# A change to a kernel

A Trainium2 kernel in raw Bass. Each change is traced through the code before it is run; then its result is given, and at the end why.

## The inputs

From the reference program:

~~~python
kernel_name = 'mk_gnn_preln_d4_gnn_r16_e433c6'
~~~

The reference program's inputs, by name, type and shape:

~~~text
x: float32 [6250, 32]
src: int32 [106250]
dst: int32 [106250]
edge_weight: float32 [106250]
L0_gnn_Wq: float32 [32, 32]
L0_gnn_Wk: float32 [32, 32]
L0_gnn_Wv: float32 [32, 32]
L0_gnn_Wo: float32 [32, 32]
L1_gnn_W1: float32 [32, 64]
L1_gnn_b1: float32 [64]
L1_gnn_g1w: float32 [64]
L1_gnn_g1b: float32 [64]
L1_gnn_g1a: float32 [64]
L1_gnn_W2: float32 [64, 64]
L1_gnn_b2: float32 [64]
L1_gnn_g2w: float32 [64]
L1_gnn_g2b: float32 [64]
L1_gnn_g2a: float32 [64]
L1_gnn_W3: float32 [64, 64]
L1_gnn_b3: float32 [64]
L1_gnn_g3w: float32 [64]
L1_gnn_g3b: float32 [64]
L1_gnn_g3a: float32 [64]
L1_gnn_W4: float32 [64, 64]
L1_gnn_b4: float32 [64]
L1_gnn_g4w: float32 [64]
L1_gnn_g4b: float32 [64]
L1_gnn_g4a: float32 [64]
L1_gnn_W5: float32 [64, 32]
L1_gnn_b5: float32 [32]
L1_gnn_g5w: float32 [32]
L1_gnn_g5b: float32 [32]
L1_gnn_g5a: float32 [32]
L2_gnn_W_fc: float32 [64, 32]
L2_gnn_W_attn: float32 [1, 128]
L2_gnn_W_encK: float32 [64, 64]
L2_gnn_b_encK: float32 [64]
L2_gnn_W_p1: float32 [64, 64]
L2_gnn_b_p1: float32 [64]
L2_gnn_W_p2: float32 [64, 64]
L2_gnn_b_p2: float32 [64]
L2_gnn_K_w0: float32 [64, 64]
L2_gnn_K_b0: float32 [64]
L2_gnn_K_w1: float32 [64, 64]
L2_gnn_K_b1: float32 [64]
L2_gnn_K_w2: float32 [64, 64]
L2_gnn_K_b2: float32 [64]
L2_gnn_U_w0: float32 [64, 64]
L2_gnn_U_b0: float32 [64]
L2_gnn_U_w1: float32 [64, 64]
L2_gnn_U_b1: float32 [64]
L2_gnn_U_w2: float32 [64, 64]
L2_gnn_U_b2: float32 [64]
L2_gnn_D: float32 [32, 32]
L3_gnn_W: float32 [64, 32]
L3_gnn_b: float32 [32]
~~~

## The kernel

This version passes the check below. Parts that the changes do not touch are left out, as marked.

~~~python
from contextlib import ExitStack
import concourse.bass as bass
from concourse import mybir
F32, I32, BF16, F16 = mybir.dt.float32, mybir.dt.int32, mybir.dt.bfloat16, mybir.dt.float16
ALU, ACT, AX = mybir.AluOpType, mybir.ActivationFunctionType, mybir.AxisListType
P = 128
N = 6250
NT = 50
NR = P * NT
NS = 49
ALIAS = NS * P
E = 106250
# ... lines 13 to 15 left out
CJ = 32
# ... lines 17 to 19 left out
HEADS, DH = 4, 8
# ... lines 21 to 42 left out
def weight_places():
    at, out = 0, {}
    for k, (name, _, _, rows, cols) in enumerate(weight_plan()):
        out[name] = (at, (P // rows) * cols)
        at += (P // rows) * cols if k < 7 else cols
# ... lines 48 to 59 left out
def build(nc, x_in, src_in, dst_in, src_t_in, w_in, weights_in, vectors_in, out):
    ctx = ExitStack()
    with ctx:
# ... lines 63 to 68 left out
        S = Semaphores()
# ... lines 70 to 138 left out
        ps = ctx.enter_context(nc.psum_tensor("ps", [P, 8 * 512], F32))
        bank = [ps[:, k * 512:(k + 1) * 512] for k in range(8)]
        psT, psO, psB, psD = ([bank[2 * k + b] for b in range(2)] for k in range(4))
        def rows(buf, f, n=CJ):
            return buf[:, 0:n * f].rearrange("p (j f) -> p j f", f=f)
# ... lines 144 to 155 left out
        def turned(buf, f, at=0):
            return buf[:, at * CJ:(at + f) * CJ].rearrange("p (f j) -> p j f", f=f)
# ... lines 158 to 269 left out
        UXP, UM = ([region(a + b * 4096, 4096) for b in range(2)] for a in (4096, 12288))
        UT, UHB = region(24576, 2048), region(26624, 2048)
        UG2 = [region(a, 2048) for a in (28672, 41188)]
        packB = [region(30720 + b * 512, 512) for b in range(2)]
        UDR = [region(37092 + b * 2048, 2048) for b in range(2)]
        MASKS = [bank[4 + b][:, 0:16 * CJ] for b in range(2)]
        DTURN = [bank[6], bank[7]]
# ... lines 277 to 306 left out
        UG = CJ // 8
# ... lines 308 to 362 left out
        def w_of(name, copy, rows_in, cols_out):
            a = WAT[name][0] + copy * cols_out
            return weights[copy * rows_in:(copy + 1) * rows_in, a:a + cols_out]
        def product_pe(pe, name, weight, source):
# ... lines 367 to 369 left out
            for i in range(len(todo) + 1):
                if i < len(todo):
                    if k + i >= 2:
                        pe.wait_ge(S["turned_copied"], k + i - 1)
                    for g in range(todo[i][1]):
                        at = (todo[i][0] + g) * P
                        last = pe.transpose(psT[(k + i) % 2][:, g * P:(g + 1) * P], source[:, at:at + P], ident[:])
                    last.then_inc(S["turned"], 1)
                if i >= 1:
# ... lines 379 to 382 left out
                    for g in range(n):
                        last = pe.matmul(psO[h % 2][:, g * width:(g + 1) * width], packT[h % 2][:, g * P:(g + 1) * P],
                                         weight, start=True, stop=True, skip_group_check=True)
                    last.then_inc(S["product"], 1)
        def product_act(act, name):
            k = FIRST[name]
            for i, (_, n) in enumerate(batches(name)):
                act.wait_ge(S["turned"], k + i + 1)
                if k + i >= 2:
                    act.wait_ge(S["product"], k + i - 1)
                act.copy(packT[(k + i) % 2][:, 0:n * P], psT[(k + i) % 2][:, 0:n * P]).then_inc(S["turned_copied"], 1)
        def product_dve(dve, name, take_out, cols_out):
            k, per = FIRST[name], P // DEPTH[name]
            for i, (g, n) in enumerate(batches(name)):
                dve.wait_ge(S["product"], k + i + 1)
                got = psO[(k + i) % 2][:, 0:n * per * cols_out].rearrange("p (t f) -> p t f", f=cols_out)
# ... lines 399 to 406 left out
        def joins_dve(dve, o, first, last, bank_of):
# ... lines 408 to 420 left out
            dve.tensor_tensor(o.ends[:, 7:8], o.ends[:, 7:8], o.ends[:, 3:4], ALU.is_gt)
# ... lines 422 to 427 left out
        def runs_dve(dve, o):
# ... lines 429 to 432 left out
            dve.tensor_scalar(has, o.count[:], 0.0, None, ALU.is_gt)
# ... lines 434 to 506 left out
        def prepare_act(act, name, o, it, b, spread, mask, n, source=None):
            act.wait_ge(S["scanned"], it * 2 + (SCANNED[name] + b + 1))
            same = cols(o.same, it, b)
            act.copy(by_feature(mask, n)[:, :, 1:CJ], same[:, 1:CJ].unsqueeze(1).broadcast_to([P, n, CJ - 1]))
            last = act.copy(m0[:], same[:, 0:1])
            if source is not None:
                act.wait_ge(S[f"loaded{b}"], it * LOADS[name] + (LOADED[name] + LOADS[name]))
                last = act.copy(by_feature(spread[0], spread[1]), source[:, 0:CJ * spread[1]].rearrange("p (j f) -> p f j", f=spread[1]))
            last.then_inc(S["prepared"], 1)
        def finish_act(act, name, it, b, f, table, scanned, to):
            act.wait_ge(S["scanned"], it * 2 + (SCANNED[name] + b + 2))
            act.copy(rows(to, f), turned(scanned, f))
            act.drain()
            act.dma_start(chunk(table, it, b), rows(to, f)).then_inc(S[f"stored{b}"], 16)
# ... lines 521 to 614 left out
        def layer_pe(pe, name, weight, rows_in, source, came=None, after=None):
            for k in range(8):
# ... lines 617 to 619 left out
                for h in range(2):
                    copy = h if rows_in == 64 else 2 * h + k // 4
                    at = 400 * (k if rows_in == 64 else k % 4)
                    a = slice(copy * rows_in, (copy + 1) * rows_in)
                    last = pe.matmul(bank[k][64 * h:64 * h + 64, 0:400], weight(copy), source[a, at:at + 400],
# ... lines 625 to 821 left out
        def weigh_act(act, name, own):
# ... lines 823 to 825 left out
            for k, used, b, _, phase, t, h in pieces(name, (0, 1)):
# ... lines 827 to 835 left out
                last = act.activation(expo[b], tanh[b], ACT.Exp, scale=0.5, bias=half[:])
                if not squared_late(b):
                    last = act.activation(tanh[b], tanh[b], ACT.Square)
# ... lines 839 to 889 left out
        def ahead_act(act):
            act.wait_ge(S["crossed"], TURN["umlp"] + 1)
            base = 4 * NS
            for i, j, phase, t, h in ahead():
# ... lines 894 to 899 left out
                act.activation(AHEAD_EXP, tanh, ACT.Exp, scale=0.5, bias=half[:]).then_inc(S["weights_made"], 1)
                act.wait_ge(S["weighed"], base + 2 * i)
                act.activation(AHEAD_SQUARE, tanh, ACT.Square).then_inc(S["weights_made"], 1)
# ... lines 903 to 1141 left out
        def rank_act(act):
            with act.Fori(0, IT) as it:
                for k in range(16):
                    act.wait_ge(S["rank_tallied"], it * 16 + (k + 1))
                    act.wait_ge(S["rank_looked"], it * 16 + (k + 1))
                    act.copy(snap[k % 2], bank[4][:, 0:GROUP * NT]).then_inc(S["rank_kept"], 1)
# ... lines 1148 to 1169 left out
        def merge_dve(dve, p, k):
# ... lines 1171 to 1174 left out
            dve.tensor_tensor(swap, ka, kb, ALU.is_gt)
# ... lines 1176 to 1299 left out
        def norm_act(act, layer, fm, relu=True):
# ... lines 1301 to 1303 left out
            act.activation(fm, fm, ACT.Relu if relu else ACT.Identity, scale=norm_cols[:, 6:7],
# ... lines 1305 to 1308 left out
        def scores_ends_dve(dve):
            top, both, shifts = sums[:, 0:4], sums[:, 4:8], sums[:, 8:20]
            scale = lambda i: over(sums[:, 20 + 4 * i:24 + 4 * i], DH + 1)
# ... lines 1312 to 1333 left out
            dve.tensor_tensor(heads(carry[:, LEFT]), heads(carry[:, LEFT]), scale(0), ALU.mult)
            ready(dve, "carry_scaled")
            dve.wait_ge(S["crossed"], 1)
            dve.tensor_tensor(heads(joined[:, LEFT]), heads(joined[:, LEFT]), scale(1), ALU.mult)
            dve.tensor_tensor(heads(T[:, 0:HK]), heads(bank[3][:, LEFT]), scale(2), ALU.mult)
# ... lines 1339 to 1351 left out
        def _(dve):
# ... lines 1353 to 1366 left out
            dve.tensor_scalar(strict[:], digits[:], part_id[:], None, ALU.is_gt)
# ... lines 1368 to 1452 left out
            for it in range(IT):
                for b in range(2):
# ... lines 1455 to 1463 left out
                    dve.wait_ge(S[f"rows{b}"], it * (16 * CJ) + 16 * CJ)
# ... lines 1465 to 1468 left out
                    dve.tensor_tensor(rows(HB, 32), turned(SPREAD, 32), rows(G[b], 64)[:, :, 0:32], ALU.mult)
# ... lines 1470 to 1496 left out
                    dve.tensor_tensor(left.rearrange("p (h k j) -> p j h k", h=HEADS, k=DH + 1)[:, :, :, 0:DH],
                                      rows(G[b], 64)[:, :, 32:64].rearrange("p j (h d) -> p j h d", d=DH),
# ... lines 1499 to 1523 left out
            dve.tensor_scalar(scalars(3), s0, 0.0, None, ALU.is_gt)
# ... lines 1525 to 1595 left out
            dve.tensor_copy(last_row[0:NT], bank[6][0:NT, 0:P])
            ready(dve, "a_dst_row")
            dve.wait_ge(S["alias_whole"], 16)
            dve.tensor_scalar(joined[:], ident[:], a_dst[:, NS:NT], None, ALU.mult)
            ready(dve, "alias_diag")
            await_shown(dve, "alias_row")
            dve.wait_ge(S["other1"], 16)
            dve.tensor_copy(OTHER["attend"][1][:, HALF - P:HALF], bank[7][:, 0:P])
            ready(dve, "alias_spread")
            hx, qn = nodes(HX, 32), QN.rearrange("p (t f) -> p t f", f=33)
            for phase in PHASES["attend"]:
                weigh_dve(dve, "attend", phase)
                if phase == 1:
                    alias_dve(dve, "attend", 33)
                    dve.wait_ge(S["sorted"], 16 * J)
                numerators_dve(dve, "attend", phase)
                for made, t, got in node_banks(f"attend{phase}0", 33, bank, NT // 2 * phase, NT // 2):
                    dve.wait_ge(S["fm_made"], made)
                    dve.tensor_scalar(rden[:, t], got[:, :, 32], 0.5, None, ALU.max)
                    dve.drain()
                    dve.reciprocal(rden[:, t], rden[:, t])
                    dve.drain()
                    dve.tensor_tensor(hx[:, t, :], got[:, :, 0:32], over(rden[:, t], 32), ALU.mult).then_inc(S["fm_taken"], 1)
                for made, t, got in node_banks(f"attend{phase}1", 33, bank[4:8], NT // 2 * phase, NT // 2):
                    dve.wait_ge(S["fm_made"], made)
                    dve.tensor_copy(qn[:, t, :], got).then_inc(S["fm_taken"], 1)
                if phase == 1:
                    edges_dve(dve)
            ready(dve, "A_in")
            ready(dve, "hx_made")
            split_dve(dve, hx, "hsum", slice(0, NS))
            ready(dve, "hx_split")
            both = KA.rearrange("p (t f) -> p t f", f=P)
            a2 = nodes(A2N, 64)
            def split_a(t, got):
                dve.tensor_copy(a2[:, t, :], got[:, :, 64:P])
                return dve.tensor_tensor(both[:, t, 64:P], got[:, :, 0:64],
                                         A_BIAS.unsqueeze(1).broadcast_to([P, got.shape[1], 64]), ALU.add)
            product_dve(dve, "A", split_a, P)
            ready(dve, "a_made")
            order_s_dve(dve)
            alias_dve(dve, "hsum", 96)
            for i in range(4):
                quarter_dve(dve, "hsum", i)
            dve.wait_ge(S["rows_read"], 16 * 8)
            for k in range(8):
                at = slice(400 * k, 400 * k + 400)
                dve.wait_ge(S["fm_made"], STEP["K0"] + k + 1)
                dve.scalar_tensor_tensor(K0[:, at], K0[:, at], K_COUNT, bank[k][:, 0:400], ALU.mult, ALU.add).then_inc(S["k0_summed"], 1)
            for made, t, got in node_banks("KW", 64, bank):
                dve.wait_ge(S["fm_made"], made)
                dve.tensor_copy(both[:, t, 0:64], got).then_inc(S["fm_taken"], 1)
            ready(dve, "ka_made")
            rest, piece, piece_bf = sums[:, 0:64], sums[:, 64:128], bias_parts[:]
            dve.tensor_copy(rest, vec_rows[:, 64:P])
            dve.memset(sums[:, 128:192], 0.0)
            for k in range(3):
                dve.drain()
                dve.tensor_copy(piece_bf, rest)
                dve.drain()
                dve.tensor_copy(piece, piece_bf)
                dve.drain()
                dve.tensor_tensor(rest, rest, piece, ALU.subtract)
                dve.scalar_tensor_tensor(sums[:, 128:192], piece, ident[:, k:k + 1], sums[:, 128:192], ALU.mult, ALU.add)
            dve.drain()
            dve.tensor_copy(piece_bf, sums[:, 128:192])
            dve.wait_ge(S["spread"], 32 * NT)
            dve.wait_ge(S["first_read"], 32)
            dve.wait_ge(S["k_kept"], 32)
            dve.wait_ge(S["spilled"], 16)
            begin(dve, carry[:], *MASKS, wide=16)
            def spread_step(k):
                dve.wait_ge(S["umlp_masked"], k + 1)
                scan(dve, MASKS[k % 2], UXP[k % 2], P, spread_carry, wide=16, goes_on=firsts[k % 2][:])
                dve.drain()
                for u in range(UG):
                    t = slice(8 * u, 8 * u + 8)
                    dve.tensor_tensor(rows(UT, 64)[:, t, :], turned(UXP[k % 2], 64, 64)[:, t, :], rows(UG2[k % 2], 64)[:, t, :],
                                      ALU.add).then_inc(S["umlp_pre"], 1)
            spread_step(0)
# ... lines 1676 to 1688 stand in the diff
                for u in range(UG):
                    t = slice(8 * u, 8 * u + 8)
# ... lines 1691 to 1697 stand in the diff
                dve.sem_inc(S[f"free{b}"], 1)
                dve.tensor_copy(turned(UM[b], 64, 64), dr)
                dve.drain()
                scan(dve, MASKS[b], UM[b], P, carry, wide=16, goes_on=firsts[b][:]).then_inc(S["scanned"], 1)
                dve.drain()
            join_rows_dve(dve, OS)
            carried_dve(dve, "umlp")
            ahead_dve(dve)
            ends_dve(dve, "umlp", P, bank[7][:, P:2 * P])
            await_ends(dve, "umlp")
            ready(dve, "hd_made")
            for name, fm in (("H", HFM), ("D", DFM1)):
                for k in range(7):
                    dve.wait_ge(S["fm_made"], STEP[name] + k + 1)
                    to, got = by_feature_of(fm, k, 7)
                    dve.tensor_copy(to, got).then_inc(S["fm_taken"], 1)
            dve.wait_ge(S["rows_read"], 16 * 12)
            dve.tensor_scalar(COUNT64S, COUNT64S, vec_cols[:, 28:29], None, ALU.mult)
            dve.drain()
            for k in range(8):
                at = slice(400 * k, 400 * k + 400)
                dve.wait_ge(S["fm_made"], STEP["dK"] + k + 1)
                dve.tensor_tensor(HFM[:, at], bank[k][:, 0:400], COUNT64S[:, at], ALU.add).then_inc(S["fm_taken"], 1)
            for k in range(8):
                at = slice(400 * k, 400 * k + 400)
                dve.wait_ge(S["fm_made"], STEP["dK2"] + k + 1)
                dve.scalar_tensor_tensor(HFM[:, at], K1[:, at], 0.0, bank[k][:, 0:400], ALU.is_gt, ALU.mult).then_inc(S["fm_taken"], 1)
            dve.tensor_tensor(K0, K0, K0, ALU.mult)
            dve.drain()
            dve.tensor_scalar(K0, K0, -1.0, 1.0, ALU.mult, ALU.add)
            dve.drain()
            for k in range(8):
                at = slice(400 * k, 400 * k + 400)
                dve.wait_ge(S["fm_made"], STEP["dK1"] + k + 1)
                dve.tensor_tensor(HFM[:, at], K0[:, at], bank[k][:, 0:400], ALU.mult).then_inc(S["fm_taken"], 1)
            for made, t, got in node_banks("GK", 32, bank):
                dve.wait_ge(S["fm_made"], made)
                dve.tensor_copy(nodes(GK, 32)[:, t, :], got).then_inc(S["fm_taken"], 1)
            ready(dve, "gk_made")
            split_dve(dve, nodes(GK, 32), "dh1", slice(0, NS))
            ready(dve, "gk_split")
            dve.wait_ge(S["alias_whole"], 32)
            split_dve(dve, nodes(GK, 32), "dh1", slice(NS, NT))
            ready(dve, "gk_whole")
            quarter_dve(dve, "dh1", 0)
            begin(dve, carry[:, 0:64], *DMASK)
            def half_turned(k):
                dve.wait_ge(S[f"loaded{k % 2}"], LOADED["dsum"] + LOADS["dsum"] * (k // 2 + 1))
                if k >= 2:
                    dve.wait_ge(S["dsum_out"], k - 1)
                dve.tensor_copy(by_feature(DM[k % 2], 32), rows(DX[k % 2], 64).rearrange("p j f -> p f j")[:, 0:32, :])
            half_turned(0)
            for k in range(2 * IT):
                b = k % 2
                dve.wait_ge(S["prepared"], PREPARED["dsum"] + k + 1)
                dve.drain()
                dve.sem_inc(S[f"free{b}"], 1)
                scan(dve, DMASK[b], DM[b], 64, carry, goes_on=firsts[b][:]).then_inc(S["scanned"], 1)
                if k + 1 < 2 * IT:
                    half_turned(k + 1)
                if k in DH_AT:
                    quarter_dve(dve, "dh1", 1 + DH_AT.index(k))
                dve.drain()
            ready(dve, "dh_made")
            carried_dve(dve, "dsum")
            ends_dve(dve, "dsum", 64, bank[3])
            await_ends(dve, "dsum")
            ready(dve, "dd_made")
            for k in range(7):
                dve.wait_ge(S["fm_made"], STEP["DD"] + k + 1)
                to, got = by_feature_of(DFM2, k, 4)
                dve.tensor_copy(to, got).then_inc(S["fm_taken"], 1)
            dhf = nodes(DHF, 32)
            for made, t, got in node_banks("dhf", 32, bank):
                dve.wait_ge(S["fm_made"], made)
                dve.tensor_copy(dhf[:, t, :], got).then_inc(S["fm_taken"], 1)
            dve.drain()
            c, tmp = scalars(0), nodes(GN, 32)
            dve.wait_ge(S["spilled"], 32)
            b33 = B33.rearrange("p (t f) -> p t f", f=33)
# ... lines 1778 to 1833 left out
            cat = nodes(region(19200, 3200), 64)
            dve.tensor_copy(cat[:, :, 0:32], h)
            dve.tensor_scalar(scalars(4), OD.count[:], 1.0, None, ALU.max)
            dve.drain()
            dve.reciprocal(scalars(4), scalars(4))
            alias_dve(dve, "mean", 96)
            for i in range(4):
                quarter_dve(dve, "mean", i)
            ready(dve, "mean_taken")
            for made, t, got in node_banks("mean", 32, bank):
                dve.wait_ge(S["fm_made"], made)
                dve.tensor_tensor(cat[:, t, 32:64], got, over(scalars(4)[:, t], 32), ALU.mult).then_inc(S["fm_taken"], 1)
            ready(dve, "L3_in")
            last = nodes(region(0, 1600), 32)
            product_dve(dve, "L3", plain(last), 32)
            dve.drain()
            dve.tensor_tensor(last, last, vec_rows[:, P:P + 32].unsqueeze(1).broadcast_to([P, NT, 32]), ALU.add)
            dve.drain()
            dve.scalar_tensor_tensor(last, last, 0.0, x, ALU.max, ALU.add)
            ready(dve, "result")
        @block.scalar
        def _(act):
            for b in range(2):
                act.sem_inc(S[f"stored{b}"], CREDIT)
                act.sem_inc(S[f"d_kept{b}"], CREDIT)
            deviation_act(act, 1)
            product_act(act, "kvq")
            with act.Fori(0, IT) as it:
                for b in range(2):
                    prepare_act(act, "scores", OD, it, b, (XP, 32), MASK, 32, X[b])
                    act.wait_ge(S["soft_shifted"], it * 2 + (b + 1))
                    step, shift = (T[:, i * HEADS * CJ:(i + 1) * HEADS * CJ] for i in (2, 3))
                    act.activation(step, step, ACT.Exp)
                    act.activation(EXPS, shift, ACT.Exp).then_inc(S["soft_exp"], 1)
                    act.wait_ge(S[f"stored{b}"], it * 16 + STORED["scores"])
                    finish_act(act, "scores", it, b, 41, R[41], M, OUT[b])
            await_made(act, "join_shifts")
            act.activation(sums[:, 20:32], sums[:, 8:20], ACT.Exp).then_inc(S["rooted"], 1)
            await_made(act, "degree")
            act.activation(scalars(2), scalars(1), ACT.Sqrt).then_inc(S["rooted"], 1)
            product_act(act, "Wo")
            deviation_act(act, 2)
            rank_act(act)
            for layer in range(1, 6):
                norm_act(act, layer, FM if layer < 5 else FM[:, 0:QUARTER], relu=layer < 5)
            deviation_act(act, 8)
            weigh_act(act, "attend", a_src)
            product_act(act, "A")
            for k in range(8):
                at = slice(400 * k, 400 * k + 400)
                act.wait_ge(S["k0_summed"], k + 1)
                act.activation(K0[:, at], K0[:, at], ACT.Tanh, bias=vec_cols[:, 23:24]).then_inc(S["fm_taken"], 1)
            act.wait_ge(S["tables_kept"], 16 * 3)
            for k in range(8):
                at = slice(400 * k, 400 * k + 400)
                act.wait_ge(S["fm_made"], STEP["K1"] + k + 1)
                act.activation(K1[:, at], bank[k][:, 0:400], ACT.Relu, bias=vec_cols[:, 24:25]).then_inc(S["fm_taken"], 1)
            for k in range(8):
                at = slice(400 * k, 400 * k + 400)
                act.wait_ge(S["fm_made"], STEP["K2"] + k + 1)
                act.activation(K2[:, at], bank[k][:, 0:400], ACT.Identity, bias=vec_cols[:, 25:26]).then_inc(S["fm_taken"], 1)
            step = lambda k: slice(k * CJ, (k + 1) * CJ)
            def source_act(k):
                act.wait_ge(S[f"loaded{k % 2}"], LOADED["umlp"] + LOADS["umlp"] * (k // 2 + 1))
                if k >= 2:
                    act.wait_ge(S["umlp_slope"], UG * (k - 1))
                act.copy(by_feature(UXP[k % 2], P), UX.rearrange("p (j f) -> p f j", f=P)).then_inc(S["prepared"], 1)
            def mask_act(k):
                act.wait_ge(S["scanned"], SCANNED["umlp"] + max(1, k))
                act.copy(by_feature(MASKS[k % 2], 16)[:, :, 1:CJ],
                         OS.same[:, k * CJ + 1:(k + 1) * CJ].unsqueeze(1).broadcast_to([P, 16, CJ - 1]))
                act.copy(firsts[k % 2][:], OS.same[:, k * CJ:k * CJ + 1]).then_inc(S["umlp_masked"], 1)
            def up_act(k):
                for u in range(UG):
                    act.wait_ge(S["umlp_pre"], UG * k + u + 1)
                    piece = UT[:, 512 * u:512 * (u + 1)]
                    act.activation(piece, piece, ACT.Tanh).then_inc(S["umlp_tanh"], 1)
                for u in range(UG):
                    act.wait_ge(S["umlp_turned"], 2 * UG * k + u + 1)
                    act.copy(packT[u % 2][:], psT[u % 2]).then_inc(S["umlp_turned_copied"], 1)
# ... lines 1914 to 1919 stand in the diff
                act.wait_ge(S[f"stored{1 - b}"], STORED["umlp"] + 16 * ((k + 1) // 2))
                act.copy(rows(UOUT, P), turned(UM[b], P))
                act.drain()
                act.dma_start(by_edge(R[P])[:, step(k), :], rows(UOUT, P)).then_inc(S[f"stored{b}"], 16)
            source_act(0)
            mask_act(0)
            source_act(1)
            up_act(0)
            for k in range(2 * IT):
                b = k % 2
                if k + 1 < 2 * IT:
# ... lines 1931 to 1937 stand in the diff
                    up_act(k + 1)
                act.wait_ge(S["umlp_taken"], UG * (k + 1))
                act.dma_start(by_edge(DE)[:, step(k), :], rows(UDR[b], 64)).then_inc(S[f"d_kept{b}"], 16)
                if k + 2 < 2 * IT:
                    source_act(k + 2)
            sums_act(2 * IT - 1)
            ahead_act(act)
            def rows_act(k):
                b = k % 2
                act.wait_ge(S[f"free{b}"], FREE["dsum"] + k // 2 + 1)
                act.dma_start(rows(DX[b], 64), by_edge(XD)[:, step(k), :]).then_inc(S[f"loaded{b}"], 16)
            def before_scan_act(k):
                b = k % 2
                act.wait_ge(S["scanned"], SCANNED["dsum"] + max(1, k))
                act.copy(by_feature(DMASK[b], 32)[:, :, 1:CJ],
                         OD.same[:, k * CJ + 1:(k + 1) * CJ].unsqueeze(1).broadcast_to([P, 32, CJ - 1]))
                act.copy(firsts[b][:], OD.same[:, k * CJ:k * CJ + 1])
                act.wait_ge(S[f"loaded{b}"], LOADED["dsum"] + LOADS["dsum"] * (k // 2 + 1))
                act.copy(by_feature(DM[b], 32, 32), rows(DX[b], 64).rearrange("p j f -> p f j")[:, 32:64, :]).then_inc(S["prepared"], 1)
            def after_scan_act(k):
                b = k % 2
                act.wait_ge(S["scanned"], SCANNED["dsum"] + k + 2)
                act.wait_ge(S[f"stored{b}"], STORED["dsum"] + 16 * (k // 2))
                act.copy(rows(DOUT[b], 64), turned(DM[b], 64)).then_inc(S["dsum_out"], 1)
                act.drain()
                act.dma_start(by_edge(R[64])[:, step(k), :], rows(DOUT[b], 64)).then_inc(S[f"stored{b}"], 16)
            for b in range(STAGES):
                act.wait_ge(S[f"given{b}"], 256 * len(range(b, 52, STAGES)))
            rows_act(0)
            rows_act(1)
            before_scan_act(0)
            before_scan_act(1)
            for k in range(2 * IT):
                if k + 2 < 2 * IT:
                    rows_act(k + 2)
                after_scan_act(k)
                if k + 2 < 2 * IT:
                    before_scan_act(k + 2)
            weigh_act(act, "back", a_dst)
            product_act(act, "D_T")
            deviation_act(act, 9)
            product_act(act, "L3")
        @block.tensor
        def _(pe):
            pe.wait_ge(S["weights"], 16 * 6)
            await_made(pe, "zeros")
            await_made(pe, "digits_made")
            for i in range(13):
                for k in range(2):
                    if i >= 2:
                        pe.wait_ge(S["edges_taken"], 2 * (i - 2) + k + 1)
                    pe.transpose(bank[2 * k + i % 2][:, 0:P], NAT[k][:, i * P:(i + 1) * P], ident[:]).then_inc(S["edges_turned"], 1)
            for h in range(2):
                pe.matmul(bank[4][64 * h:64 * h + 64, 0:29], VROWS, ident[0:29, 0:29], start=True, stop=True, skip_group_check=True)
            for q in range(4):
                pe.matmul(bank[4][32 * q:32 * q + 32, 32:36], VROWS5, ident[0:4, 0:4], start=True, stop=True, skip_group_check=True)
            square = lambda name: w_of(name, 0, 64, 64)
            fc = w_of("fc", 0, 64, 32)
            for k, name in enumerate(("p1_T", "p2_T", "encK_T")):
                last = pe.matmul(bank[5][0:64, 32 * k:32 * k + 32], square(name), fc, start=True, stop=True, skip_group_check=True)
            last.then_inc(S["shown"], 1)
            await_made(pe, "chain_made")
            chain = [CHAIN[0:64, 32 * k:32 * k + 32] for k in range(3)]
            for q in range(4):
                for k, name in enumerate(("U0_T", "U0_T", "K0_T")):
                    pe.matmul(bank[6][32 * q:32 * q + 32, 64 * k:64 * k + 64], chain[k], square(name), start=True, stop=True,
                              skip_group_check=True)
            for h in range(2):
                for k, name in enumerate(("U0_T", "U0_T", "K0_T")):
                    pe.matmul(bank[7][64 * h:64 * h + 64, 32 * k:32 * k + 32], square(name), chain[k], start=True, stop=True,
                              skip_group_check=True)
                pe.matmul(bank[4][64 * h:64 * h + 64, 40:41], square("K0_T"), vec_cols[0:64, 20:21], start=True, stop=True,
                          skip_group_check=True)
            for k in range(2):
                pe.matmul(bank[4][:, 64 + 32 * k:96 + 32 * k], vec_cols[0:64, 18 + k:19 + k].broadcast_to([64, P]), fc, start=True,
                          stop=True, skip_group_check=True)
            pe.matmul(bank[4][:, P:P + 64], sums[0:64, 200:201].broadcast_to([64, P]), square("U0_T"), start=True, stop=True,
                      skip_group_check=True).then_inc(S["shown"], 1)
            joins_pe(pe, OD, psB[0])
            before_pe(pe, OD)
            product_pe(pe, "kvq", weights[:, WAT["kvq"][0]:WAT["kvq"][0] + 384], HN)
            count_pe(pe)
            scores_ends_pe(pe)
            product_pe(pe, "Wo", weights[:, WAT["Wo"][0]:WAT["Wo"][0] + P], ATTN)
            starts_pe(pe)
            rank_pe(pe)
            small_ident = lambda g: ident[32 * g:32 * g + 32, 32 * g:32 * g + 32]
            for layer, f in GCN.items():
                if layer == 1:
                    await_made(pe, "own_made")
                else:
                    pe.wait_ge(S["fm_taken"], STEP[f"nm{layer}"] + (4 if layer == 5 else 7))
                dense_pe(pe, f"gcn{layer}", nodes(OWN, f), f)
                if layer == 1:
                    layer_pe(pe, "W1", lambda c: w_of("L1_W1", c, 32, 64), 32, OWN, came="agg_taken")
                norm_pe(pe, layer, 32 if layer == 5 else 64)
                pe.wait_ge(S["normed"], layer)
                if layer < 5:
                    name, g = f"L1_W{layer + 1}", GCN[layer + 1]
                    to_nodes_pe(pe, f"nm{layer + 1}", FM, 64, g, lambda c: w_of(name, c, 64, g), bank)
            to_nodes_pe(pe, "x2", FM[:, 0:QUARTER], 32, 32, small_ident, bank)
            await_made(pe, "x1_made")
            pe.transpose(bank[6][0:NT, 0:P], a_dst[:], ident[:]).then_inc(S["shown"], 1)
            await_made(pe, "alias_diag")
            pe.matmul(bank[7][:, 0:P], ones[:], joined[:], start=True, stop=True, skip_group_check=True).then_inc(S["shown"], 1)
            await_made(pe, "alias_spread")
            for phase in PHASES["attend"]:
                pe.wait_ge(S["fm_taken"], STEP[f"attend{phase}0"])
                weigh_pe(pe, "attend", X1S.rearrange("p (t f) -> p t f", f=33), phase)
                numerators_pe(pe, "attend", phase)
            product_pe(pe, "A", WA, region(27250, 1664))
            joins_pe(pe, OS, bank[0])
            def hsum_waits(i):
                if i == 0:
                    await_made(pe, "hx_split")
                if i == 1:
                    await_made(pe, "a_made")
                    pe.wait_ge(S["order_built"], 2)
            dense3_pe(pe, "hsum", True, hsum_waits)
            counts_layer_pe(pe, "K0", SUMS3["hsum"])
            layer_pe(pe, "K1", lambda c: w_of("K1_T", c, 64, 64), 64, K0, after="K0")
            layer_pe(pe, "K2", lambda c: w_of("K2_T", c, 64, 64), 64, K1, after="K1")
            to_nodes_pe(pe, "KW", K2, 64, 64, lambda c: w_of("U2", c, 64, 64), bank)
            up, down = WAT["U1_T"][0], WAT["U1"][0]
            pe.wait_ge(S["fm_taken"], STEP["KW"] + 7)
            def turn(n, source, u):
                if n >= 2:
                    pe.wait_ge(S["umlp_turned_copied"], n - 1)
                for i in range(4):
                    last = pe.transpose(psT[u % 2][:, i * P:(i + 1) * P], source[:, (4 * u + i) * P:(4 * u + i + 1) * P], ident[:])
                last.then_inc(S["umlp_turned"], 1)
            def up_pe(k):
                n = 2 * UG * k
                for u in range(UG + 1):
                    if u < UG:
                        pe.wait_ge(S["umlp_tanh"], UG * k + u + 1)
                        turn(n + u, UT, u)
                    if u == 0:
                        continue
# ... lines 2077 to 2082 stand in the diff
                    pe.wait_ge(S["umlp_turned_copied"], n + v + 1)
                    for i in range(4):
                        last = pe.matmul(psO[v % 2][:, i * P:(i + 1) * P], packT[v % 2][:, i * P:(i + 1) * P],
                                         weights[:, up:up + P], start=False, stop=True, skip_group_check=True)
                    last.then_inc(S["umlp_up"], 1)
            def down_pe(k):
                n = 2 * UG * k + UG
                for u in range(UG + 1):
                    if u < UG:
                        pe.wait_ge(S["umlp_slope"], UG * k + u + 1)
                        turn(n + u, UHB, u)
                    if u == 0:
                        continue
                    v = u - 1
                    if UG * k + v >= 2:
                        pe.wait_ge(S["umlp_taken"], UG * k + v - 1)
                    pe.wait_ge(S["umlp_turned_copied"], n + v + 1)
                    for i in range(4):
                        last = pe.matmul(DTURN[v % 2][:, i * P:(i + 1) * P], packB[v % 2][:, i * P:(i + 1) * P],
                                         weights[:, down:down + P], start=True, stop=True)
                    last.then_inc(S["umlp_down"], 1)
            up_pe(0)
            for k in range(2 * IT):
                down_pe(k)
                if k + 1 < 2 * IT:
                    up_pe(k + 1)
            ends_pe(pe, "umlp", OS, P, bank[7][:, P:2 * P])
            await_made(pe, "hd_made")
            hd = HD.rearrange("p (t f) -> p t f", f=P)
            to_features_pe(pe, "H", hd[:, :, 0:64], 7)
            to_features_pe(pe, "D", hd[:, :, 64:P], 7)
            layer_pe(pe, "dK", lambda c: w_of("U2_T", c, 64, 64), 64, HFM)
            layer_pe(pe, "dK2", lambda c: w_of("K2", c, 64, 64), 64, HFM, after="dK")
            layer_pe(pe, "dK1", lambda c: w_of("K1", c, 64, 64), 64, HFM, after="dK2")
            to_nodes_pe(pe, "GK", HFM, 64, 32, lambda c: WG[64 * c:64 * c + 64, :], bank)
            dense3_pe(pe, "dh1", False, lambda i: await_made(pe, "gk_split"))
            ends_pe(pe, "dsum", OD, 64, bank[3])
            await_made(pe, "dd_made")
            to_features_pe(pe, "DD", nodes(DD, 64), 4)
            await_made(pe, "dh_made")
            to_nodes_pe(pe, "dhf", DFM1, 64, 32, lambda c: WD1[64 * c:64 * c + 64, :], bank,
                        more=((DFM2, 64, lambda c: WD2[64 * c:64 * c + 64, :]), (SUMS3["dh1"], 96, lambda c: fold[32][0:96, 0:32])))
            await_made(pe, "b_made")
            for phase in PHASES["back"]:
                pe.wait_ge(S["fm_taken"], STEP[f"back{phase}0"])
                weigh_pe(pe, "back", B33.rearrange("p (t f) -> p t f", f=33), phase)
                numerators_pe(pe, "back", phase)
            product_pe(pe, "D_T", weights[:, WAT["D_T"][0]:WAT["D_T"][0] + P], region(3200, 1664))
            dense3_pe(pe, "mean", True, lambda i: await_made(pe, "h3_split"))
            await_made(pe, "mean_taken")
            to_nodes_pe(pe, "mean", SUMS3["mean"], 96, 32, lambda c: fold[32][0:96, 0:32], bank)
            product_pe(pe, "L3", weights[:, WAT["L3_W"][0]:WAT["L3_W"][0] + 64], region(19200, 3200))
        @block.gpsimd
        def _(pool):
            pool.iota(digits[:], [[1, P]], base=0, channel_multiplier=0, allow_small_or_imprecise_dtypes=True)
            pool.iota(part_id[:], [[0, 1]], base=0, channel_multiplier=1, allow_small_or_imprecise_dtypes=True)
            pool.iota(node_id[:], [[P, NT]], base=0, channel_multiplier=1, allow_small_or_imprecise_dtypes=True)
            pool.iota(FOLD_I[:, 0:1], [[0, 1]], base=0, channel_multiplier=1)
            pool.iota(SEARCHED.bitcast(I32)[:, P:2 * P], [[1, P]], base=0, channel_multiplier=0)
            pool.iota(E_I, [[1, J]], base=0, channel_multiplier=J)
            pool.iota(SDW_I, [[P, J]], base=0, channel_multiplier=1)
            pool.drain()
            pool.sem_inc(S["iotas"], 1)
            search_pool(pool, OD)
            pool.wait_ge(S["order_built"], 1)
            pool.wait_ge(S["filled"], 16 * FILLS)
            await_made(pool, "kvq_made")
            for t in range(NT):
                put(pool, XQ, OD.start[:, t:t + 1], Q[:, t * 32:(t + 1) * 32]).then_inc(S["spread"], 16)
            pool.wait_ge(S["tables_kept"], 16 * 2)
            fetch(pool, spread_carry[:, 0:32], TB["q"], OD.first[:]).then_inc(S["first_read"], 16)
            join_end_pool(pool, OD)
            with pool.Fori(0, IT) as it:
                for b in range(2):
                    pool.wait_ge(S[f"fed{b}"], it * 16 + 16)
                    pool.sem_inc(S["paced"], 1)
                    for j in range(CJ):
                        fetch(pool, G[b][:, j * 64:(j + 1) * 64], TB["kv"], idx[b][:, j:j + 1]).then_inc(S[f"rows{b}"], 16)
            ends_pool(pool, "scores", OD, 41, ENDS41)
            await_made(pool, "w_cells_made")
# ... lines 2163 to 2219 left out
        def _(sp):
# ... lines 2221 to 2258 left out
            for step in range(2 * IT):
# ... lines 2260 to 2263 left out
                sp.dma_start(rows(X[b], 32), by_edge(XQ)[:, at, :]).then_inc(S[f"loaded{b}"], 16)
# ... lines 2265 to 2322 left out
            for step in range(2 * IT):
# ... lines 2324 to 2327 left out
                sp.dma_start(rows(UX, P), by_edge(XK)[:, at, :]).then_inc(S[f"loaded{b}"], 16)
                for c in (2 * step, 2 * step + 1):
                    sp.wait_ge(S[f"staged_kept{c % STAGES}"], 16 * (c // STAGES + 1))
                sp.dma_start(rows(UG2[b], 64), by_edge(A2E)[:, at, :]).then_inc(S[f"loaded{b}"], 16)
# ... lines 2332 to 2363 left out
def kernel(**inputs):
# ... lines 2365 to 2375 left out
    for name, source, transposed, rows, cols in weight_plan():
        parts = [np.asarray(inputs[s]) for s in (source if isinstance(source, tuple) else (source,))]
        w = np.concatenate([p.T if transposed else p for p in parts], axis=1)
        for i in range(P // rows):
            at = places[name][0] + i * cols
            weights[i * rows:(i + 1) * rows, at:at + cols] = w
# ... lines 2382 to 2397 left out
~~~

## The check

Each version is built for the chip and then run in the instruction-level simulator with its race detector on. The run must end, and the outputs must be finite and agree with the reference within bounds. A version can fail by a data race, a semaphore race, a deadlock, NaN or inf, wrong values, a read of memory that it has not written, or a refusal by the build. The simulator fills memory that was never written with NaN and refuses most reads of bytes that still belong to an earlier tile.

## Change 1, to the kernel above

~~~diff
--- before.py
+++ after.py
@@ -1676,13 +1676,11 @@
             for k in range(2 * IT):
                 b = k % 2
                 slope, hb, dr = rows(UG2[b], 64), rows(UHB, 64), rows(UDR[b], 64)
-                dve.wait_ge(S["umlp_tanh"], UG * (k + 1))
-                dve.scalar_tensor_tensor(slope, rows(UT, 64), -1.0, rows(UT, 64), ALU.mult, ALU.mult)
                 for u in range(UG):
                     t = slice(8 * u, 8 * u + 8)
                     dve.wait_ge(S["umlp_relu"], UG * k + u + 1)
-                    dve.scalar_tensor_tensor(hb[:, t, :], turned(UM[b], 64)[:, t, :], 0.0, turned(UXP[b], 64)[:, t, :], ALU.is_gt,
-                                             ALU.mult).then_inc(S["umlp_slope"], 1)
+                    dve.scalar_tensor_tensor(hb[:, t, :], psO[u % 2].rearrange("p (j f) -> p j f", f=64), 0.0,
+                                             turned(UXP[b], 64)[:, t, :], ALU.is_gt, ALU.mult).then_inc(S["umlp_slope"], 1)
                 dve.drain()
                 if k + 1 < 2 * IT:
                     spread_step(k + 1)
@@ -1691,7 +1689,7 @@
                     dve.wait_ge(S["umlp_down"], UG * k + u + 1)
                     if u == 0:
                         dve.wait_ge(S[f"d_kept{b}"], CREDIT + 16 * (k // 2))
-                    last = dve.scalar_tensor_tensor(dr[:, t, :], slope[:, t, :], 1.0, DTURN[u % 2].rearrange("p (j f) -> p j f", f=64),
+                    last = dve.scalar_tensor_tensor(dr[:, t, :], slope[:, t, :], -1.0, DTURN[u % 2].rearrange("p (j f) -> p j f", f=64),
                                                     ALU.add, ALU.mult)
                     last.then_inc(S["umlp_taken"], 1)
                 dve.drain()
@@ -1914,6 +1912,7 @@
                     act.wait_ge(S["umlp_up"], UG * k + u + 1)
                     act.activation(turned(UM[k % 2], 64)[:, 8 * u:8 * u + 8, :],
                                    psO[u % 2].rearrange("p (j f) -> p j f", f=64), ACT.Relu).then_inc(S["umlp_relu"], 1)
+                act.activation(UG2[k % 2], UT, ACT.Square)
             def sums_act(k):
                 b = k % 2
                 act.wait_ge(S["scanned"], SCANNED["umlp"] + k + 2)
@@ -1931,7 +1930,7 @@
                     mask_act(k + 1)
                 for u in range(UG):
                     act.wait_ge(S["umlp_turned"], 2 * UG * k + UG + u + 1)
-                    act.copy(packB[u % 2], psT[u % 2]).then_inc(S["umlp_turned_copied"], 1)
+                    act.activation(packB[u % 2], psT[u % 2], ACT.Copy, scale=-1.0).then_inc(S["umlp_turned_copied"], 1)
                 if k >= 1:
                     sums_act(k - 1)
                 if k + 1 < 2 * IT:
@@ -2077,6 +2076,7 @@
                     v = u - 1
                     if UG * k + v >= 2:
                         pe.wait_ge(S["umlp_relu"], UG * k + v - 1)
+                        pe.wait_ge(S["umlp_slope"], UG * k + v - 1)
                     pe.matmul(psO[v % 2].rearrange("p (j f) -> p j f", f=64), ones_bf[:],
                               bias_parts[:].unsqueeze(1).broadcast_to([P, 8, 64]),
                               start=True, stop=False, skip_group_check=True)
~~~

### Trace

1. The hunks, in order.
 - DVE main loop: the `umlp_tanh` wait and the write of `slope` (UG2[b]) from UT go. The mask input of `hb` becomes psO[u % 2] (banks 2 and 3) instead of UM[b].
 - DVE `dr`: the scalar 1.0 becomes -1.0.
 - ACT `up_act`: a Square from UT into UG2[k % 2] is appended.
 - ACT packB: the copy becomes Copy with scale -1.0.
 - PE `up_pe`: a second wait, on `umlp_slope`, precedes the psO write.

2. Arithmetic. Before: (-t² + 1)·D. After: packB is negated, so DTURN holds -D, and (t² - 1)·(-D) gives the same value. Negation is exact in floating point, and an ACTIVATE multiplies by its scale. The mask relu(z) > 0 equals z > 0. Values agree.

3. Legality. `hb` takes psO as [128, 8, 64] (512 fp32, one bank), and UXP and the output have the same shape. Only one tensor input is in PSUM, within the Trainium skill's PSUM limit of one for VectorE. Square is 2048 to 2048 columns; packB and psT are both 512. No new space is used.

4. Does Square read finished tanh output? UG = 4. At k=0, tanh increments `umlp_tanh` to 4. PE waits `UG * k + u + 1` before each `turn`, and ACT then waits `umlp_turned` at `2 * UG * k + u + 1`. At u=3 that is 4, so all four tanh pieces have completed by semaphore before Square issues. For k=1 the wait is 12, after tanh count 8. No same-engine stale read remains.

5. Does Square overwrite UG2 while `spread_step` still reads it? That step adds `rows(UG2[k % 2], 64)` into UT and increments `umlp_pre` four times. ACT waits `UG * k + u + 1` up to 4(k+1) before tanh. Those reads are therefore over, and the loaded data had landed before them.

6. The removed DVE read of UT had been on the engine that overwrites UT. Can `spread_step(k + 1)` overwrite UT under Square(k)? The `umlp_relu` wait does not cover Square, because relu precedes it. However, `spread_step(k+1)` begins with `dve.wait_ge(S["umlp_masked"], k + 2)`. On ACT, `mask_act(k + 1)` stands in iteration k, after `up_act(k)`: up_act(0) precedes the loop, and up_act(5) stands in iteration 4 before mask_act(6) in iteration 5. The skill's PSUM page gives ScalarE's queue as strict FIFO, and the mask's increment follows Square's completion in that order. The overwrite is held off. At the last k there is no further spread step.

7. RAW on UG2 for `dr(k)`: Square(k) precedes the packB activations on ACT. They increment `umlp_turned_copied`, PE waits `n + v + 1` before the down matmul, and DVE waits `umlp_down` at `UG * k + u + 1`. That chain orders every slice. DVE increments `free{b}` after `dr` and its drain. SP's wait before refilling UG2 is in omitted lines; the increment's place is unchanged.

8. psO bank conflicts. ACT relu(k,u) reads bank 2+u%2; DVE reads it only after `umlp_relu` reaches 4k+u+1. PE's next write to that bank is v=u+2, behind `umlp_slope` ≥ 4k+v-1 = 4k+u+1. Across steps, v=0 of k=1 waits 3, meaning slope(0,2), the last reader of bank 2; v=1 waits 4, the last reader of bank 3. Meanwhile relu(u+1) is in the other bank. No PE, ACT and DVE overlap.

9. Does the added wait close a cycle? At k=0, v=2 needs slope 1; DVE gets there after spread_step(0) and relu 1, both reachable. At k=1, v=2 needs slope 5, hence DVE must finish iteration 0: spread_step(1) needs mask_act(1), and `dr` needs down_pe(0), packB and `d_kept`. ACT issues those masks and packB before up_act(1), and PE runs down_pe(0) before up_pe(1). `d_kept` at k needs only step k-2's DMA, issued before up_act(k). DVE's remaining copy and scan show no further wait. For a middle k the same order holds; at the last k, no up step follows. `source_act(k+2)` waits slope 4(k+1), after up_act(k+1), and DVE has supplied them by then.

10. UM still needs relu before the scan: DVE keeps all four relu waits. UXP is drained after its scan inside `spread_step`. `umlp_slope` has one incrementing engine, DVE, so counts cannot be mixed.

11. The riskiest access is Square's read of UT against the next spread step's write, closed by the `umlp_masked` wait of k + 2. Nothing traced fails; the version should pass. The residual risk is in the omitted lines.

Verdict before the run: it passes the check (chance of passing: 90 in 100).

### Result

The version passed the check. It also gave the right result on a Trainium2 chip.

## Why change 1 passed

A near version failed with a data race:

~~~text
PsumBankConflict: PSUM bank conflict (core 0): Activation READ(ps) and the earlier DVE READ(ps) both use PSUM bank 2, partitions 0-31, and nothing orders them: the earlier instruction is DVE instruction #4347 and engine Activation is only synchronized with DVE instructions through #4346.
[cut]
~~~

From that version to this one:

~~~diff
--- before.py
+++ after.py
@@ -1679,5 +1679,5 @@
                 for u in range(UG):
                     t = slice(8 * u, 8 * u + 8)
-                    dve.wait_ge(S["umlp_up"], UG * k + u + 1)
+                    dve.wait_ge(S["umlp_relu"], UG * k + u + 1)
                     dve.scalar_tensor_tensor(hb[:, t, :], psO[u % 2].rearrange("p (j f) -> p j f", f=64), 0.0,
                                              turned(UXP[b], 64)[:, t, :], ALU.is_gt, ALU.mult).then_inc(S["umlp_slope"], 1)
~~~

The weakest place is the new read of `psO[u % 2]` by the Vector engine. ACT's Relu in `up_act` already reads that bank after `umlp_up` reaches `UG * k + u + 1`. `dve.wait_ge(S["umlp_relu"], UG * k + u + 1)` keeps the two readers apart, because that Relu increments `umlp_relu` when it completes.

The near version waited on `umlp_up` at the same count. Both engines were then released by the same matmul, and the checker reported that Activation READ and the earlier DVE READ "both use PSUM bank 2" with nothing ordering them. The message names no loop trip; likely it is the Relu and the mask of the same `u`. The rule is in the Trainium skill's page "PSUM — Partial Sum Buffer": two engines may not touch one bank and quadrant at once, two reads included. The message agrees.

Reuse of the bank is closed by PE's added `pe.wait_ge(S["umlp_slope"], UG * k + v - 1)`. For v = u + 2 it needs 4k + u + 1, the count left by the mask read of `u`. ACT's Relu of u + 2 waits for that later matmul.

The algebra holds: (t² - 1) times a negated product equals the old (1 - t²) times the product. The chip run also gave the right result; the near version's run on a chip is not run.

The trace in hindsight. The forecast was right. Step 8 decided it: the mask read follows `umlp_relu`, and PE's next write to the bank waits for slope 4k+u+1; for k=1 the first two waits are 3 and 4, the last readers of banks 2 and 3. Recounting steps 4, 6 and 9 gives 12 turned, mask count k+2, and slopes 1 and 5, as written. Step 7 left SP's wait before the UG2 refill to omitted lines. The pass settles that doubt for the checker, and the right chip result shows no harm there in that run.

To carry over. When a second engine starts to read a PSUM bank directly, order it after the first reader's completion and not merely after the matmul, and make the bank's next writer wait for both readers.
